# A change to a kernel

A Trainium2 kernel in Tile for eight cores. Each change is traced through the code before it is run; then its result is given, and at the end why.

## The inputs

From the reference program:

~~~python
kernel_name = 'mk_vit_tower_d1_tok_img1024_r4_37e685'
~~~

The reference program's inputs, by name, type and shape, before any split over the cores:

~~~text
x: bfloat16 [64, 3, 96, 96]
L0_tok_W: bfloat16 [256, 768]
L0_tok_b: bfloat16 [256]
L0_tok_cls_token: bfloat16 [1, 1, 256]
L0_tok_pos_enc: bfloat16 [1, 37, 256]
L0_attn_time_mix_k: bfloat16 [256]
L0_attn_time_mix_v: bfloat16 [256]
L0_attn_time_mix_r: bfloat16 [256]
L0_attn_time_decay: bfloat16 [256]
L0_attn_time_first: bfloat16 [256]
L0_attn_Wk: bfloat16 [256, 256]
L0_attn_Wv: bfloat16 [256, 256]
L0_attn_Wr: bfloat16 [256, 256]
L0_attn_Wo: bfloat16 [256, 256]
L0_attn_ln_w: bfloat16 [256]
L0_attn_ln_b: bfloat16 [256]
L0_ffn_w_gate: bfloat16 [704, 256]
L0_ffn_w_up: bfloat16 [704, 256]
L0_ffn_w_down: bfloat16 [256, 704]
~~~

## The kernel

This version passes the check below. Lines that stand in the diff are not repeated here, as marked.

~~~python
import ml_dtypes
import numpy as np
from concourse import mybir
from concourse.masks import make_identity
BF = mybir.dt.bfloat16
F16 = mybir.dt.float16
F32R = mybir.dt.float32r
F32 = mybir.dt.float32
I32 = mybir.dt.int32
I16 = mybir.dt.int16
ALU = mybir.AluOpType
ACTF = mybir.ActivationFunctionType
AX = mybir.AxisListType
NB = 8
T = 37
NT = NB * T
TP = T + 1
NP = NB * TP
D = 256
TILES = [(0, 128), (128, 128), (256, 40)]
CHUNKS = [(0, 128), (128, 128), (256, 96), (352, 128), (480, 128), (608, 96)]
EPS = 1e-5
NUDGE = 1.0 - 2.0**-22
def input_shard_spec():
    rows4 = ("core_b", "hbm")
    allc = ("core_a", "core_b", "hbm")
    return {
        "x": (allc, None, None, None),
        "L0_attn_Wk": (rows4, "core_a"),
        "L0_attn_Wv": (rows4, "core_a"),
        "L0_attn_Wr": (rows4, "core_a"),
        "L0_attn_Wo": (rows4, "core_a"),
        "L0_attn_time_mix_k": ("core_a",),
        "L0_attn_time_mix_v": ("core_a",),
        "L0_attn_time_mix_r": ("core_a",),
        "L0_ffn_w_gate": (rows4, "core_a"),
        "L0_ffn_w_up": (rows4, "core_a"),
        "L0_ffn_w_down": (allc, None),
    }
def kernel(tc, ins, outs):
    nc = tc.nc
    out = outs[0]
    groups = [list(range(8))]
    onehot_np = np.zeros((39, NT), np.float32)
    for b in range(NB):
        for t in range(T):
# ... lines 47 to 55 stand in the diff
        tc.sbuf_pool(name="wk", bufs=3) as wk,
        tc.psum_pool(name="ps", bufs=1) as ps,
    ):
        mm = lambda name, shape=(128, 2, 512), dt=F32: ps.tile(list(shape), dt, name=name, tag="mm2", bufs=3)
        tp = lambda shape, name, dt=BF: ps.tile(shape, dt, name=name, tag="tp", bufs=2)
        bc = lambda ap, n: ap.unsqueeze(2).broadcast_to([ap.shape[0], ap.shape[1], n])
        w_sb = sb.tile([128, 2, 768], BF, name="w_sb")
        x_sb = sb.tile([96, 3, 768], BF, name="x_sb")
        aw = sb.tile([64, 4, 128], BF, name="aw")
        qw = sb.tile([128, 688], BF, name="qw")
        tmix = sb.tile([128, 3], BF, name="tmix")
        pv = sb.tile([128, 8], BF, name="pv")
        posb = sb.tile([39, D], BF, name="posb")
        onehot = sb.tile([39, NT], BF, name="onehot")
        ident = sb.tile([128, 128], BF, name="ident")
        ident32 = sb.tile([128, 128], F32, name="ident32")
        wmop = sb.tile([128, 512], BF, name="wmop")
        man = tc.manual_schedule(engines={ET.PE, ET.Activation, ET.DVE, ET.Pool, ET.SP})
# ... lines 74 to 105 stand in the diff
        zero = sb.tile([128, NP], F32, name="zero")
        mhalf = sb.tile([128, 2], F32, name="mhalf")
        xqz = sb.tile([128, 2, 168], F32R, name="xqz")
        dsnd = sb.tile([128, 6, 32], BF, name="dsnd")
        nc.vector.memset(xTv[:, :, :, 0:1], 0.0)
        xtv = xtT[:, :, 0:NP].rearrange("p k (b t) -> p k b t", t=TP)
        nc.vector.memset(xtv[:, :, :, 0:1].bitcast(F32), 0.0)
        nc.vector.memset(xtT[:, :, NP : NP + 2].bitcast(F32), 0.0)
        nc.vector.memset(mhalf[:], -0.5)
        nc.vector.memset(zero[:], 0.0)
        def warm(k):
            wt = mm("warm")
            for _ in range(k):
                nc.tensor.matmul(wt[:, 0, :], wmop[:, 0:128], wmop[:], start=True, stop=True)
        qmax = sb.tile([128, 43], F32, name="qmax")
        qsc = sb.tile([128, 43], F32, name="qsc")
        qinv = sb.tile([128, 43], F32, name="qinv")
        qx = sb.tile([128, 43, 16], F32, name="qx")
        qm = sb.tile([128, 43, 16], BF, name="qm")
        qt = sb.tile([128, 43, 16], F32, name="qt")
        wq = sb.tile([128, 512], F32, name="wq")
        wqd = sb.tile([128, 176], BF, name="wqd")
# ... lines 128 to 142 stand in the diff
        mixs = sb.tile([128, 2, 3], F32, name="mixs")
        xcs = []
        def xcopy(c):
            xc = wk.tile([96, 6, 128], BF, name="xc")
            nc.vector.tensor_copy(
                xc.rearrange("p n (q e) -> p n q e", e=16),
                x_sb[:, c, :].rearrange("p (q n e) -> p n q e", q=8, e=16),
            )
            xcs.append(xc)
        def xpart(c):
            xtp = tp([128, 6, 96], "xtp")
            for nw in range(6):
                nc.tensor.transpose(xtp[:, nw, :], xcs[c][:, nw, :], ident[0:96, 0:96])
            src = xtp.rearrange("p w (n h b) -> p h b n w", h=2, b=8)
            for h in range(2):
                dst = xTv[:, 2 * c + h, :, 1:].rearrange("p b (n w) -> p b n w", w=6)
                (nc.vector.tensor_copy if h == 0 else nc.scalar.copy)(dst, src[:, h])
        def wpart(hf):
            wtp = mm("wtp", (128, 2, 1024), BF)
            for f in range(6):
# ... lines 163 to 181 stand in the diff
        nc.vector.tensor_copy(mixs[:, 0, :], tmix[:])
        nc.vector.tensor_scalar(mixs[:, 1, :], tmix[:], -1.0, 1.0, ALU.mult, ALU.add)
        for i in range(3):
            for j in range(2):
                if i < 2:
                    nc.vector.tensor_scalar(asnd[:, 2 * i + j], apt[:, i, :], mixs[:, j, i : i + 1], None, ALU.mult)
# ... lines 188 to 194 stand in the diff
                incs.append(
                    cc.remote_dma_broadcast_einops(
                        arcvs[g][:], asnd[:, lo:hi], remote_sem=cc.sems[g], repeat="R p j f -> S p j R f"
                    )
# ... lines 199 to 210 stand in the diff
        dec = sb.tile([128, 2], F32, name="dec")
        dec2 = sb.tile([128, 2], F32, name="dec2")
        decf = sb.tile([128, 2, NP], F32, name="decf")
        nc.scalar.copy(pvf[:], pv[:, 0:6])
        nc.scalar.activation(first[:], pv[:, 6:8], ACTF.Exp)
        nc.scalar.activation(silu1[:], zero[:, 0:1], ACTF.Silu)
        nc.scalar.activation(dec[:], pvf[:, 4:6], ACTF.Tanh, scale=0.5)
# ... lines 218 to 235 stand in the diff
        rrs = [wk.tile([128, 2], F32, name="rr") for _ in range(3)]
        def stat(i):
            nc.vector.bn_stats(sts[i][0 : TILES[i][1]], hs[i])
        def aggr(i):
            n = TILES[i][1]
# ... lines 241 to 247 stand in the diff
        stat(2)
        aggr(1)
        aggr(2)
        xps = [tp([128, NT], "xps", F32) for _ in range(2)]
        for i, (t0, n) in enumerate(TILES):
            xh = wk.tile([128, 256], F32, name="xh")
            nc.vector.tensor_scalar(xh[0:n], hs[i], mvs[i][0:n, 0:1], rrs[i][0:n, 1:2], ALU.subtract, ALU.mult)
            for k in range(2):
                nc.tensor.transpose(xps[k][:, t0 : t0 + n], xh[0:n, k * 128 : k * 128 + 128], ident32[0:n, 0:n])
            if i < 2:
                warm(1)
# ... lines 259 to 274 stand in the diff
            qsc[:, 0:32].rearrange("p (g j) -> p g j", g=4).unsqueeze(3).broadcast_to([128, 4, 8, 16]),
            ALU.mult,
        )
        fsnd = sb.tile([128, 352], F32R, name="fsnd")
        frcv = sb.tile([128, 8, 352], F32R, name="frcv")
        drcv = sb.tile([128, 8, 6, 32], BF, name="drcv")
        def gather_gate_up():
            fpt = tp([128, 4, 88], "fpt", F32)
            for g in range(4):
                nc.tensor.transpose(fpt[:, g, :], wq[0:88, g * 128 : g * 128 + 128], ident32[0:88, 0:88])
            for g in range(2):
                nc.scalar.copy(
                    fsnd[:, g * 176 : g * 176 + 176].rearrange("p (i j) -> p j i", i=16),
                    fpt[:, 2 * g : 2 * g + 2, :].rearrange("p a b -> p (a b)").rearrange("p (j i) -> p j i", i=16),
                )
        krs, vps = [mm("kr0"), None], None
        zT = sb.tile([128, 2, NT], F32R, name="zT")
        v37 = lambda a: a.rearrange("p (b t) -> p b t", t=TP)[:, :, 0:T]
        for m in range(2):
            if m == 1:
                krs[1] = mm("kr1")
            kr = krs[m]
            for i in range(3):
                if i == 2 and m == 0:
                    vps = mm("vps")
                dst = kr[:, i, 0:NP] if i < 2 else vps[:, m, 0:NP]
                for j in range(2):
                    for k in range(2):
                        nc.tensor.matmul(
                            dst,
                            arv[2 * i + j][:, k, 128 * m : 128 * m + 128],
                            xtT[:, k, 1 - j : 1 - j + NP],
                            start=(j == 0 and k == 0),
                            stop=(j == 1 and k == 1),
                        )
            S = wk.tile([128, NP], F32, name="S")
            nc.vector.tensor_tensor_scan(S[:], decf[:, m, :], kr[:, 0, 0:NP], 0.0, ALU.mult, ALU.add)
            G = wk.tile([128, NP], F32, name="G")
            nc.vector.scalar_tensor_tensor(G[:], S[:], first[:, m : m + 1], kr[:, 0, 0:NP], ALU.mult, ALU.add)
            th = wk.tile([128, NP], F32, name="th")
            nc.scalar.activation(th[:], kr[:, 1, 0:NP], ACTF.Tanh, scale=0.5)
            VR = wk.tile([128, NP], F32, name="VR")
            nc.vector.scalar_tensor_tensor(VR[:], th[:], 1.0, vps[:, m, 0:NP], ALU.add, ALU.mult)
            (nc.gpsimd if m == 0 else nc.vector).tensor_tensor(
# ... lines 319 to 371 stand in the diff
            y = ypss[i]
# ... lines 373 to 379 stand in the diff
                hc[0:n], y.rearrange("p (k j i) -> p k i j", k=2, i=16), ACTF.Identity, bias=mv[0:n, 0:1], scale=-1.0
            )
            ve = wk.tile([128, 1], F32, name="ve2")
            rr = wk.tile([128, 1], F32, name="rr2")
            nc.vector.tensor_scalar(ve[0:n], mv[0:n, 1:2], EPS, None, ALU.add)
# ... lines 385 to 428 stand in the diff
            nc.scalar.copy(h2s[i][0:n], ypss[i])
        def gate_up(i):
            if i < 2:
                gps, ups = mm("gps"), mm("ups")
                n = TILES[i][1]
                for w, dst in ((0, gps), (176, ups)):
                    for s in range(2):
                        for k in range(2):
                            nc.tensor.matmul(
                                dst[0:n, s, 0:352],
                                xqTs[i][:, k, 0:n],
                                frcv_v[:, 2 * s : 2 * s + 2, k, w : w + 176],
                                start=(k == 0),
                                stop=(k == 1),
                            )
                return gps[0:n, :, 0:352], ups[0:n, :, 0:352]
            gu = mm("gu2")
            for a, w in ((0, 0), (1, 176)):
                for s in range(2):
                    for k in range(2):
                        nc.tensor.matmul(
                            gu[0:104, a, 0:352],
                            xqz[:, k, 64 - 64 * s : 168 - 64 * s],
                            frcv_v[:, 2 * s : 2 * s + 2, k, w : w + 176],
                            start=(s == 0 and k == 0),
# ... lines 454 to 461 stand in the diff
            p = n if i < 2 else 104
            B = 2 * H
# ... lines 464 to 552 stand in the diff
            (nc.sync, nc.scalar, nc.sync)[i].dma_start(out=of[t0 : t0 + n], in_=orcvs[i][0:n])
~~~

## The check

Each version is built for the chip and then run in the instruction-level simulator with its race detector on. The run must end, and the outputs must be finite and agree with the reference within bounds. A version can fail by a data race, a semaphore race, a deadlock, NaN or inf, wrong values, a read of memory that it has not written, or a refusal by the build. The simulator fills memory that was never written with NaN and refuses most reads of bytes that still belong to an earlier tile. Tile gives a tile its slot at its first write; tiles of one tag take their slots in the order in which the code first writes them, while other ready work may be reordered; a deadlock over slots is found when the kernel is built.

## Change 1, to the kernel above

~~~diff
--- before.py
+++ after.py
@@ -47,9 +47,6 @@
             onehot_np[t, b * T + t] = 1.0
             onehot_np[37 if t else 38, b * T + t] = 1.0
     onehot_d = nc.inline_tensor(onehot_np.astype(ml_dtypes.bfloat16), name="onehotc")
-    def step(g, times=1):
-        for _ in range(times):
-            next(g, None)
     ET = mybir.EngineType
     with (
         tc.sbuf_pool(name="sb", bufs=1) as sb,
@@ -74,32 +71,36 @@
         man.__enter__()
         nc.vector.memset(qw[64:128, 0:512], 0.0)
         nc.vector.memset(wmop[:], 0.0)
+        make_identity(nc, ident32[:])
+        nc.gpsimd.tensor_copy(ident[:], ident32[:])
         xv = ins["x"].rearrange("b c (g q) w -> c g b (q w)", q=8)
         wv = ins["L0_tok_W"][:, :].rearrange("(h p) f -> h p f", p=128)
-        for i, n in enumerate(("gate", "up")):
-            nc.scalar.dma_start(
+        for c in range(3):
+            nc.sync.dma_start(out=x_sb[:, c, :], in_=xv[c])
+        for hf in range(2):
+            nc.scalar.dma_start(out=w_sb[:, hf, :], in_=wv[hf])
+        for eng, (i, n) in ((nc.scalar, (1, "up")), (nc.gpsimd, (0, "gate"))):
+            eng.dma_start(
                 out=qw[0:88, 256 * i : 256 * i + 256].rearrange("p (g c) -> p g c", g=2),
                 in_=ins["L0_ffn_w_" + n][:, :].rearrange("(g p) c -> p g c", g=2),
             )
-        nc.scalar.dma_start(out=w_sb[:, 0, :], in_=wv[0])
-        for c in range(3):
-            nc.sync.dma_start(out=x_sb[:, c, :], in_=xv[c])
-        nc.sync.dma_start(out=w_sb[:, 1, :], in_=wv[1])
         for i, n in enumerate(("Wk", "Wr", "Wv", "Wo")):
             nc.sync.dma_start(out=aw[:, i, :], in_=ins["L0_attn_" + n][:, :])
         nc.sync.dma_start(out=onehot[:], in_=onehot_d[:, :])
+        for i, n in enumerate("krv"):
+            nc.gpsimd.dma_start(
+                out=tmix[:, i : i + 1], in_=ins["L0_attn_time_mix_" + n][:].rearrange("(p o) -> p o", o=1)
+            )
         nc.gpsimd.dma_start(
             out=qw[:, 512:688], in_=ins["L0_ffn_w_down"][:, :].rearrange("r (P f) -> P r f", P=4)
         )
-        make_identity(nc, ident32[:])
-        nc.gpsimd.tensor_copy(ident[:], ident32[:])
-        for i, n in enumerate("krv"):
-            nc.gpsimd.dma_start(
-                out=tmix[:, i : i + 1], in_=ins["L0_attn_time_mix_" + n][:].rearrange("(p o) -> p o", o=1)
-            )
         nc.gpsimd.dma_start(out=posb[0:37, :], in_=ins["L0_tok_pos_enc"][0])
         nc.gpsimd.dma_start(out=posb[37:38, :], in_=ins["L0_tok_b"][:].rearrange("(o d) -> o d", o=1))
         nc.gpsimd.dma_start(out=posb[38:39, :], in_=ins["L0_tok_cls_token"][0])
+        for i, n in enumerate(("ln_w", "ln_b", "time_decay", "time_first")):
+            nc.gpsimd.dma_start(
+                out=pv[:, 2 * i : 2 * i + 2], in_=ins["L0_attn_" + n][:].rearrange("(k p) -> p k", p=128)
+            )
         xT = sb.tile([128, 6, NT], BF, name="xT")
         xTv = xT.rearrange("p f (b t) -> p f b t", t=T)
         xtT = sb.tile([128, 2, NP + 2], F32R, name="xtT")
@@ -128,15 +129,6 @@
         wd2 = sb.tile([32, 4, 176], BF, name="wd2")
         qwv = qw.rearrange("p (b e) -> p b e", e=16)
         C32 = 2.0**22
-        nc.vector.tensor_reduce(qmax[:], qwv, AX.X, ALU.max, apply_absolute_value=True)
-        nc.vector.tensor_scalar(qsc[:], qmax[:], 1.0 / 6.0, 1e-12, ALU.mult, ALU.max)
-        nc.vector.reciprocal(qinv[:], qsc[:])
-        nc.vector.tensor_scalar(qinv[:], qinv[:], NUDGE, None, ALU.mult)
-        nc.gpsimd.tensor_tensor(qx[:], qwv, bc(qinv[:], 16), ALU.mult)
-        for i, n in enumerate(("ln_w", "ln_b", "time_decay", "time_first")):
-            nc.gpsimd.dma_start(
-                out=pv[:, 2 * i : 2 * i + 2], in_=ins["L0_attn_" + n][:].rearrange("(k p) -> p k", p=128)
-            )
         wT = sb.tile([128, 6, 256], BF, name="wT")
         asnd = sb.tile([128, 7, 64], F32R, name="asnd")
         arcvs = [sb.tile([128, j, 8, 64], F32R, name="arcv%d" % i) for i, j in enumerate((2, 2, 3))]
@@ -163,19 +155,19 @@
                 nc.tensor.transpose(
                     wtp[:, 0, f * 128 : f * 128 + 128], w_sb[:, hf, f * 128 : f * 128 + 128], ident[:]
                 )
-            nc.scalar.copy(
+            (nc.scalar.copy if hf == 0 else nc.vector.tensor_copy)(
                 wT[:, :, hf * 128 : hf * 128 + 128], wtp[:, 0, 0:768].rearrange("p (f d) -> p f d", f=6)
             )
-        warm(8)
+        warm(6)
         xcopy(0)
+        xcopy(1)
         xpart(0)
-        wpart(0)
-        xcopy(1)
         xcopy(2)
         xpart(1)
         xpart(2)
+        wpart(0)
         wpart(1)
-        nc.scalar.activation(qm[:], qx[:], ACTF.Abs, scale=C32)
+        warm(2)
         apt = tp([128, 4, 64], "apt")
         for i in range(4):
             nc.tensor.transpose(apt[:, i, :], aw[:, i, :], ident[0:64, 0:64])
@@ -188,7 +180,10 @@
                 else:
                     nc.scalar.activation(asnd[:, 2 * i + j], apt[:, i, :], ACTF.Copy, scale=mixs[:, j, i : i + 1])
         nc.scalar.activation(asnd[:, 6], apt[:, 3, :], ACTF.Copy, scale=0.5)
-        nc.vector.tensor_scalar(qm[:], qm[:], 1.5 * C32, None, ALU.max)
+        nc.vector.tensor_reduce(qmax[:], qwv, AX.X, ALU.max, apply_absolute_value=True)
+        nc.vector.tensor_scalar(qsc[:], qmax[:], 1.0 / 6.0, 1e-12, ALU.mult, ALU.max)
+        nc.vector.reciprocal(qinv[:], qsc[:])
+        nc.vector.tensor_scalar(qinv[:], qinv[:], NUDGE, None, ALU.mult)
         with tc.collective(replica_groups=groups, shared_outs=[a[:] for a in arcvs], sems=3) as cc:
             incs = []
             for g, (lo, hi) in enumerate(((0, 2), (2, 4), (4, 7))):
@@ -199,12 +194,12 @@
                 )
             for g in range(3):
                 cc.wait_inc(cc.sems[g], incs[g], acquire=[arcvs[g][:]])
+        nc.gpsimd.tensor_tensor(qx[:], qwv, bc(qinv[:], 16), ALU.mult)
         arv = [a[:, j].rearrange("p (k P) f -> p k (P f)", k=2) for a in arcvs for j in range(a.shape[1])]
         G_, D_ = (0, 32), (32, 43)
         def round_fp4(lo, hi):
             nc.gpsimd.tensor_tensor(qt[:, lo:hi], qx[:, lo:hi], qm[:, lo:hi], ALU.add)
             nc.gpsimd.tensor_tensor(qx[:, lo:hi], qt[:, lo:hi], qm[:, lo:hi], ALU.subtract)
-        round_fp4(*G_)
         pvf = sb.tile([128, 6], F32, name="pvf")
         first = sb.tile([128, 2], F32, name="first")
         silu1 = sb.tile([128, 1], F32, name="silu1")
@@ -218,18 +213,16 @@
         nc.scalar.activation(dec2[:], dec[:], ACTF.Copy, scale=0.5, bias=0.5)
         for k in range(2):
             nc.scalar.activation(decf[:, k, :], zero[:], ACTF.Identity, bias=dec2[:, k : k + 1])
+        nc.scalar.activation(qm[:], qx[:], ACTF.Abs, scale=C32)
         hs, ha = [], []
         hpa, hpb = mm("hpa"), mm("hpb")
         for i, (t0, n) in enumerate(TILES):
             hs.append((hpa, hpa, hpb)[i][0:n, i % 2, 0:256])
-        for fs in ((0,), (1,), (2,), (3, 4, 5, 6)):
-            for i, (t0, n) in enumerate(TILES):
-                for f in fs:
-                    if f < 6:
-                        nc.tensor.matmul(hs[i], xT[:, f, t0 : t0 + n], wT[:, f, :], start=(f == 0), stop=False)
-                    else:
-                        nc.tensor.matmul(hs[i], onehot[:, t0 : t0 + n], posb[:], start=False, stop=True)
-        warm(6)
+        for i, (t0, n) in enumerate(TILES):
+            for f in range(6):
+                nc.tensor.matmul(hs[i], xT[:, f, t0 : t0 + n], wT[:, f, :], start=(f == 0), stop=False)
+            nc.tensor.matmul(hs[i], onehot[:, t0 : t0 + n], posb[:], start=False, stop=True)
+        warm(5)
         sts = [wk.tile([128, 6], F32, name="st") for _ in range(3)]
         mvs = [wk.tile([128, 2], F32, name="mv") for _ in range(3)]
         ves = [wk.tile([128, 2], F32, name="ve") for _ in range(3)]
@@ -241,7 +234,8 @@
             mv, ve, rr = mvs[i], ves[i], rrs[i]
             nc.vector.bn_aggr(mv[0:n], sts[i][0:n])
             nc.vector.tensor_scalar(ve[0:n, 1:2], mv[0:n, 1:2], 1.0 + EPS, EPS * EPS, ALU.mult, ALU.add)
-            nc.gpsimd.tensor_tensor(rr[0:n, 1:2], ve[0:n, 1:2], mhalf[0:n, 1:2], ALU.pow)
+            nc.vector.tensor_scalar(ve[0:n, 0:1], mv[0:n, 1:2], EPS, None, ALU.add)
+            nc.gpsimd.tensor_tensor(rr[0:n], ve[0:n], mhalf[0:n], ALU.pow)
         stat(0)
         stat(1)
         aggr(0)
@@ -259,16 +253,16 @@
         xpv = [a.rearrange("p (b t) -> p b t", t=T) for a in xps]
         nc.scalar.activation(xtv[:, 1, :, 1:], xpv[1], ACTF.Identity, bias=pvf[:, 3:4], scale=pvf[:, 1:2])
         nc.vector.tensor_scalar(xtv[:, 0, :, 1:], xpv[0], pvf[:, 0:1], pvf[:, 2:3], ALU.mult, ALU.add)
+        nc.vector.tensor_scalar(qm[:], qm[:], 1.5 * C32, None, ALU.max)
         nc.gpsimd.memset(decf.rearrange("p k (b t) -> p k b t", t=TP)[:, :, :, 0:1], 0.0)
         for i, (t0, n) in enumerate(TILES):
             s1 = wk.tile([128, 2], F32, name="s1")
-            nc.gpsimd.tensor_scalar(ves[i][0:n, 0:1], mvs[i][0:n, 1:2], EPS, None, ALU.add)
-            nc.gpsimd.tensor_tensor(rrs[i][0:n, 0:1], ves[i][0:n, 0:1], mhalf[0:n, 0:1], ALU.pow)
             nc.gpsimd.tensor_scalar(s1[0:n, 0:1], rrs[i][0:n, 0:1], 1.0, None, ALU.add)
             nc.gpsimd.tensor_scalar(s1[0:n, 1:2], mvs[i][0:n, 0:1], rrs[i][0:n, 0:1], -1.0, ALU.mult, ALU.mult)
             hat = wk.tile([128, 256], F32, name="hat")
             nc.scalar.activation(hat[0:n], hs[i], ACTF.Identity, bias=s1[0:n, 1:2], scale=s1[0:n, 0:1])
             ha.append(hat)
+        round_fp4(*G_)
         nc.gpsimd.tensor_tensor(
             wq.rearrange("p (g i j) -> p g j i", g=4, i=16),
             qx[:, 0:32, :].rearrange("p (g j) i -> p g j i", g=4),
@@ -319,53 +313,57 @@
                 zT[:, m, :].rearrange("p (b t) -> p b t", t=T), v37(G), v37(VR), ALU.mult
             )
         gather_gate_up()
-        with tc.collective(replica_groups=groups, shared_outs=[frcv[:], drcv[:]], sems=2) as cc:
-            inc = cc.remote_dma_broadcast_einops(frcv[:], fsnd[:], remote_sem=cc.sems[0], repeat="R p f -> S p R f")
-            round_fp4(*D_)
-            nc.gpsimd.tensor_tensor(
-                wqd.rearrange("p (i j) -> p j i", i=16), qx[:, 32:43, :], bc(qsc[:, 32:43], 16), ALU.mult
-            )
-            for P in range(4):
-                nc.sync.dma_start(out=wd2[:, P, :], in_=wqd[32 * P : 32 * P + 32, :])
-            wd2f = wd2.rearrange("p a b -> p (a b)")
-            nc.gpsimd.memset(dsnd[96:128], 0.0)
-            def down_shard():
-                dpt = tp([128, 6, 32], "dpt")
-                for ch in range(6):
-                    o, n = CHUNKS[ch]
-                    nc.tensor.transpose(dpt[0:n, ch, :], wd2f[:, o : o + n], ident[0:32, 0:32])
-                nc.scalar.copy(dsnd[0:96], dpt[0:96])
-                for s in range(2):
-                    nc.scalar.copy(dsnd[96:128, 3 * s : 3 * s + 2], dpt[96:128, 3 * s : 3 * s + 2])
-            hqs = [sb.tile([128, 736 if i < 2 else 384], BF, name="hq%d" % i) for i in range(3)]
-            nc.gpsimd.memset(xqz[:].bitcast(F32), 0.0)
-            for i in range(3):
-                nc.gpsimd.memset(hqs[i][:, 704 if i < 2 else 352 :], 0.0)
-            ypss = []
-            for i, (t0, n) in enumerate(TILES):
-                if i != 1:
-                    yps = mm("yps")
-                y = yps[0:n, i % 2, 0:256]
-                nc.tensor.matmul(y, ident32[0:n, 0:n], ha[i][0:n], start=True, stop=False)
-                for k in range(2):
-                    nc.tensor.matmul(y, zT[:, k, t0 : t0 + n], arv[6][:, k, :], start=False, stop=(k == 1))
-                ypss.append(y)
-            warm(8)
-            down_shard()
-            warm(6)
-            inc2 = cc.remote_dma_broadcast_einops(
-                drcv.rearrange("p r a b -> p r (a b)"),
-                dsnd.rearrange("p a b -> p (a b)"),
-                remote_sem=cc.sems[1],
-                repeat="R p f -> S p R f",
-            )
-            cc.wait_inc(cc.sems[0], inc, acquire=[frcv[:]])
-            cc.wait_inc(cc.sems[1], inc2, acquire=[drcv[:]])
         frcv_v = frcv.rearrange("p (k P) f -> p P k f", k=2)
-        h2s, xqTs = [None] * 3, [None] * 3
+        ocs = [sb.tile([128, 256], BF, name="oc%d" % i) for i in range(3)]
+        orcvs = [sb.tile([128, 8, 256], BF, name="orcv%d" % i) for i in range(3)]
+        col = tc.collective(
+            replica_groups=groups,
+            shared_outs=[frcv[:], drcv[:]] + [orcvs[i][0 : TILES[i][1]] for i in range(3)],
+            sems=5,
+        )
+        cc = col.__enter__()
+        incs = [cc.remote_dma_broadcast_einops(frcv[:], fsnd[:], remote_sem=cc.sems[0], repeat="R p f -> S p R f")]
+        round_fp4(*D_)
+        nc.gpsimd.tensor_tensor(
+            wqd.rearrange("p (i j) -> p j i", i=16), qx[:, 32:43, :], bc(qsc[:, 32:43], 16), ALU.mult
+        )
+        for P in range(4):
+            nc.sync.dma_start(out=wd2[:, P, :], in_=wqd[32 * P : 32 * P + 32, :])
+        wd2f = wd2.rearrange("p a b -> p (a b)")
+        hqs = [sb.tile([128, 736 if i < 2 else 384], BF, name="hq%d" % i) for i in range(3)]
         r6c = sb.tile([128, 2], F32, name="r6c")
+        nc.gpsimd.memset(dsnd[96:128], 0.0)
+        nc.gpsimd.memset(xqz[:].bitcast(F32), 0.0)
+        for i in range(3):
+            nc.gpsimd.memset(hqs[i][:, 704 if i < 2 else 352 :], 0.0)
         nc.gpsimd.memset(r6c[:, 0:1], 1.0 / 6.0)
         nc.gpsimd.memset(r6c[:, 1:2], -NUDGE)
+        def down_shard():
+            dpt = tp([128, 6, 32], "dpt")
+            for ch in range(6):
+                o, n = CHUNKS[ch]
+                nc.tensor.transpose(dpt[0:n, ch, :], wd2f[:, o : o + n], ident[0:32, 0:32])
+            nc.scalar.copy(dsnd[0:96], dpt[0:96])
+            for s in range(2):
+                nc.scalar.copy(dsnd[96:128, 3 * s : 3 * s + 2], dpt[96:128, 3 * s : 3 * s + 2])
+            incs.append(
+                cc.remote_dma_broadcast_einops(
+                    drcv.rearrange("p r a b -> p r (a b)"),
+                    dsnd.rearrange("p a b -> p (a b)"),
+                    remote_sem=cc.sems[1],
+                    repeat="R p f -> S p R f",
+                )
+            )
+        ypss = []
+        for i, (t0, n) in enumerate(TILES):
+            if i != 1:
+                yps = mm("yps")
+            ypss.append(yps[0:n, i % 2, 0:256])
+            nc.tensor.matmul(ypss[i], ident32[0:n, 0:n], ha[i][0:n], start=True, stop=False)
+        for i, (t0, n) in enumerate(TILES):
+            for k in range(2):
+                nc.tensor.matmul(ypss[i], zT[:, k, t0 : t0 + n], arv[6][:, k, :], start=False, stop=(k == 1))
+        h2s, xqTs = [None] * 3, [None] * 3
         def ln2(i):
             t0, n = TILES[i]
             eng = nc.gpsimd if i == 2 else nc.vector
@@ -373,7 +371,7 @@
             st = wk.tile([128, 6], F32, name="st2")
             mv = wk.tile([128, 2], F32, name="mv2")
             nc.vector.bn_stats(st[0:n], y)
-            yield
+            yield "stats"
             nc.vector.bn_aggr(mv[0:n], st[0:n])
             hc = wk.tile([128, 2, 16, 8], F32, name="hc")
             nc.scalar.activation(
@@ -385,44 +383,45 @@
             nc.gpsimd.tensor_tensor(rr[0:n], ve[0:n], mhalf[0:n, 0:1], ALU.pow)
             r6 = wk.tile([128, 2], F32, name="r6")
             nc.gpsimd.tensor_tensor(r6[0:n], rr[0:n].broadcast_to([n, 2]), r6c[0:n], ALU.mult)
-            yield
+            yield "aggr"
             bm = wk.tile([128, 2, 8], F32, name="bm")
             nc.vector.tensor_reduce(
                 bm[0:n], hc[0:n].rearrange("p k i j -> p k j i"), AX.X, ALU.max, apply_absolute_value=True
             )
-            yield
+            yield "red"
             sc = wk.tile([128, 2, 8], F32, name="sc")
             iv = wk.tile([128, 2, 8], F32, name="iv")
             nc.vector.tensor_scalar(sc[0:n], bm[0:n], r6[0:n, 0:1], 1e-12, ALU.mult, ALU.max)
-            yield
+            yield "sc"
             nc.vector.reciprocal(iv[0:n], sc[0:n])
-            yield
+            yield "rec"
             nc.vector.tensor_scalar(iv[0:n], iv[0:n], r6[0:n, 1:2], None, ALU.mult)
-            yield
+            yield "iv"
             bci = lambda a: a.unsqueeze(2).broadcast_to([n, 2, 16, 8])
             xn = wk.tile([128, 2, 16, 8], F32, name="xn")
             M = wk.tile([128, 2, 16, 8], BF, name="M")
             eng.tensor_tensor(xn[0:n], hc[0:n], bci(iv[0:n]), ALU.mult)
+            yield "xn"
             nc.scalar.activation(M[0:n], xn[0:n], ACTF.Abs, scale=C32)
-            yield
+            yield "abs"
             nc.vector.tensor_scalar(M[0:n], M[0:n], 1.5 * C32, None, ALU.max)
-            yield
+            yield "max"
             eng.tensor_tensor(xn[0:n], xn[0:n], M[0:n], ALU.add)
-            yield
+            yield "add"
             eng.tensor_tensor(xn[0:n], xn[0:n], M[0:n], ALU.subtract)
-            yield
+            yield "sub"
             xq = wk.tile([128, 2, 16, 8], F32, name="xq")
             eng.tensor_tensor(xq[0:n], xn[0:n], bci(sc[0:n]), ALU.mult)
             xqp = tp([128, 2, 128], "xqp", F32)
             for k in range(2):
                 nc.tensor.transpose(xqp[:, k, 0:n], xq[0:n, k].rearrange("p i j -> p (i j)"), ident32[0:n, 0:n])
+            yield "xq"
             if i < 2:
-                xqT = sb.tile([128, 2, 128], F32R, name="xqT_%d" % i)
-                nc.scalar.copy(xqT[:, :, 0:n], xqp[:, :, 0:n])
-                xqTs[i] = xqT
+                xqTs[i] = sb.tile([128, 2, 128], F32R, name="xqT_%d" % i)
+                nc.scalar.copy(xqTs[i][:, :, 0:n], xqp[:, :, 0:n])
             else:
                 nc.scalar.copy(xqz[:, :, 64 : 64 + n], xqp[:, :, 0:n])
-            yield
+            yield "copy"
         def keep_h2(i):
             n = TILES[i][1]
             h2s[i] = sb.tile([128, 256], F32, name="h2_%d" % i)
@@ -454,8 +453,6 @@
                             stop=(s == 1 and k == 1),
                         )
             return gu[0:104, 0:1, 0:352], gu[0:104, 1:2, 0:352]
-        ocs = [sb.tile([128, 256], BF, name="oc%d" % i) for i in range(3)]
-        orcvs = [sb.tile([128, 8, 256], BF, name="orcv%d" % i) for i in range(3)]
         def ffn(i):
             t0, n = TILES[i]
             H = 2 if i < 2 else 1
@@ -464,89 +461,89 @@
             gv, uv = gate_up(i)
             sg = sb.tile([128, H, 352], F32, name="sg%d" % i)
             nc.scalar.activation(sg[0:p], gv, ACTF.Silu)
-            yield
+            yield "gu"
             hh = sb.tile([128, B, 16, 11], F32, name="hh%d" % i)
             nc.vector.tensor_tensor(hh[0:p].rearrange("p (a c) i j -> p a (c i j)", a=H), sg[0:p], uv, ALU.mult)
-            yield
+            yield "hh"
             bm = sb.tile([128, B, 11], F32, name="hbm%d" % i)
             nc.vector.tensor_reduce(
                 bm[0:p], hh[0:p].rearrange("p a i j -> p a j i"), AX.X, ALU.max, apply_absolute_value=True
             )
-            yield
+            yield "red"
             sc = sb.tile([128, B, 11], F32, name="hsc%d" % i)
             iv = sb.tile([128, B, 11], F32, name="hiv%d" % i)
             scb = sb.tile([128, B, 11], BF, name="hscb%d" % i)
             nc.vector.tensor_scalar(sc[0:p], bm[0:p], 1.0 / 6.0, 1e-12, ALU.mult, ALU.max)
-            yield
+            yield "sc"
             nc.vector.reciprocal(iv[0:p], sc[0:p])
             nc.gpsimd.tensor_copy(scb[0:p], sc[0:p])
-            yield
-            bci = lambda a: a.unsqueeze(2).broadcast_to([p, B, 16, 11])
+            yield "rec"
             xn = sb.tile([128, B, 16, 11], F16, name="hxn%d" % i)
             M = sb.tile([128, B, 16, 11], BF, name="hM%d" % i)
-            if i < 2:
-                bx = lambda a, b: iv[0:p, a:b].unsqueeze(2).broadcast_to([p, b - a, 16, 11])
-                nc.gpsimd.tensor_tensor(xn[0:p, 3:4], hh[0:p, 3:4], bx(3, 4), ALU.mult)
-                nc.vector.tensor_tensor(xn[0:p, 0:3], hh[0:p, 0:3], bx(0, 3), ALU.mult)
-            else:
-                nc.gpsimd.tensor_tensor(xn[0:p], hh[0:p], bci(iv[0:p]), ALU.mult)
+            bx = lambda v, a, b: v[0:p, a:b].unsqueeze(2).broadcast_to([p, b - a, 16, 11])
+            cut = 3 if i < 2 else 0
+            nc.gpsimd.tensor_tensor(xn[0:p, cut:B], hh[0:p, cut:B], bx(iv, cut, B), ALU.mult)
+            if cut:
+                nc.vector.tensor_tensor(xn[0:p, 0:cut], hh[0:p, 0:cut], bx(iv, 0, cut), ALU.mult)
+            yield "xn"
             nc.scalar.activation(M[0:p], xn[0:p], ACTF.Abs, scale=512.0)
-            yield
+            yield "abs"
             nc.vector.tensor_scalar(M[0:p], M[0:p], 768.0, None, ALU.max)
-            yield
+            yield "max"
             nc.vector.tensor_tensor(xn[0:p], xn[0:p], M[0:p], ALU.add)
-            yield
+            yield "add"
             nc.vector.tensor_tensor(xn[0:p], xn[0:p], M[0:p], ALU.subtract)
-            yield
+            yield "sub"
             hq = hqs[i]
             hqv = hq[0:p, 0 : B * 176].rearrange("p (a i j) -> p a i j", a=B, i=16)
-            nc.vector.tensor_tensor(hqv, xn[0:p], bci(scb[0:p]), ALU.mult)
+            nc.vector.tensor_tensor(hqv, xn[0:p], bx(scb, 0, B), ALU.mult)
             C = 3 * H
             hqp = tp([128, C, 128], "hqp%d" % i)
             for ch in range(C):
                 o = CHUNKS[ch][0]
                 nc.tensor.transpose(hqp[:, ch, 0:p], hq[0:p, o : o + 128], ident[0:p, 0:p])
+            yield "hq"
             hqT = sb.tile([128, C, 128], BF, name="hqT%d" % i)
             (nc.scalar.copy if i < 2 else nc.vector.tensor_copy)(hqT[:, :, 0:p], hqp[:, :, 0:p])
+            yield "copy"
             d = tp([128, 256], "dps%d" % i, F32)
             nc.tensor.matmul(d[0:n], ident32[0:n, 0:n], h2s[i][0:n], start=True, stop=False)
             for ch in range(6):
                 K = CHUNKS[ch][1]
                 lhs = hqT[0:K, ch, 0:n] if i < 2 else hqT[0:K, ch % 3, 64 * (ch // 3) : 64 * (ch // 3) + n]
                 nc.tensor.matmul(d[0:n], lhs, drcv[0:K, :, ch, :], start=False, stop=(ch == 5))
-            yield
+            yield "down"
             (nc.scalar.copy if i < 2 else nc.vector.tensor_copy)(ocs[i][0:n], d[0:n])
-            yield
-        L = [ln2(i) for i in range(3)]
-        F = [ffn(i) for i in range(3)]
-        A0, A1, A2 = L
-        KEEP = [15, 17, 19]
-        B0, B1, B2 = F
-        order = [
-            A0, A1, A0, A2, A1, A2,
-            A0, A0, A1, A0, A1, A0, A1, A0, A1, A2, A1, A0, A0, A2, A0, A2, A0, A2,
-            A2, B0, A1, A1, A2, A1, A1, B1, A2, A2, A2,
-            B0, B0, B0, B1, B0, B0, B2, B1, B0, B0, B1, B0, B1, B0, B1, B2, B2, B1, B1, B2, B1, B2, B1,
-            B2, B0, B2, B2, B2, B2, B1, B2,
-        ]
-        for k, g in enumerate(order):
-            step(g)
-            if k in KEEP:
-                keep_h2(KEEP.index(k))
-        for g in L + F:
-            assert next(g, None) is None
-        with tc.collective(
-            replica_groups=groups, shared_outs=[orcvs[i][0 : TILES[i][1]] for i in range(3)], sems=3
-        ) as cc:
-            incs = []
-            for i, (t0, n) in enumerate(TILES):
-                incs.append(
-                    cc.remote_dma_broadcast_einops(
-                        orcvs[i][0:n], ocs[i][0:n], remote_sem=cc.sems[i], repeat="R p f -> S p R f"
-                    )
+            incs.append(
+                cc.remote_dma_broadcast_einops(
+                    orcvs[i][0:n], ocs[i][0:n], remote_sem=cc.sems[2 + i], repeat="R p f -> S p R f"
                 )
-            for i, (t0, n) in enumerate(TILES):
-                cc.wait_inc(cc.sems[i], incs[i], acquire=[orcvs[i][0:n]])
+            )
+            yield "oc"
+        lane = {"A%d" % i: ln2(i) for i in range(3)} | {"B%d" % i: ffn(i) for i in range(3)}
+        def go(text):
+            for tok in text.split():
+                g, st = tok.split(".")
+                got = next(lane[g])
+                assert got == st, (tok, got)
+        go("A0.stats A1.stats A0.aggr A2.stats A1.aggr A2.aggr")
+        warm(18)
+        go("A0.red A0.sc A1.red A0.rec A1.sc A0.iv A1.rec A0.xn A0.abs A1.iv A1.xn A1.abs")
+        keep_h2(0)
+        keep_h2(1)
+        go("A2.red A0.max A0.add A2.sc A0.sub A2.rec A0.xq A0.copy A2.iv A2.xn A1.max A1.add")
+        warm(1)
+        go("A2.abs B0.gu")
+        keep_h2(2)
+        go("A1.sub A1.xq A1.copy A2.max A2.add B1.gu A2.sub A2.xq A2.copy")
+        down_shard()
+        warm(6)
+        go("B0.hh B0.red B0.sc B1.hh B0.rec B0.xn B0.abs B2.gu B1.red B0.max B0.add B1.sc B0.sub B1.rec B0.hq")
+        go("B1.xn B1.abs B0.copy B0.down B2.hh B2.red B1.max B2.sc B2.rec B2.xn B1.add B1.sub B2.abs B0.oc")
+        go("B1.hq B1.copy B2.max B2.add B2.sub B2.hq B1.down B2.copy B2.down B1.oc B2.oc")
+        for k, dst in enumerate([frcv[:], drcv[:]] + [orcvs[i][0 : TILES[i][1]] for i in range(3)]):
+            cc.wait_inc(cc.sems[k], incs[k], acquire=[dst])
+        col.__exit__(None, None, None)
         man.__exit__(None, None, None)
         of = out.rearrange("b t d -> (b t) d").rearrange("(r n) d -> n r d", r=8)
         for i, (t0, n) in enumerate(TILES):
~~~

### Trace

1. Hunks in order.
- `step` is deleted.
- Input DMAs move between the sync, scalar and gpsimd queues; `make_identity` and the `pv` loads move up.
- The `qmax`/`qsc`/`qinv` chain moves past the attention sends. `qx`, the `qm` Abs, the `qm` max and `round_fp4(*G_)` move later.
- `wpart(1)` evacuates on VectorE. The warm counts and the order of `xcopy`, `xpart` and `wpart` change.
- The token matmuls run tile by tile.
- `aggr` computes both columns of `ve` and `rr`.
- The second and third collectives become one, `col`, with five semaphores. `down_shard` sends `drcv` itself, the `oc` stage sends `orcvs`, and all five `wait_inc` calls move to the end.
- The generators yield names and `go` drives them.

2. Stage names. For A0 the `go` strings give stats, aggr, red, sc, rec, iv, xn, abs, max, add, sub, xq, copy, which is the yield order of `ln2`. A1 and A2 read the same. B0 gives gu, hh, red, sc, rec, xn, abs, max, add, sub, hq, copy, down, oc; B1 and B2 match it. No assertion fires.

3. List indices. `incs` starts with the `frcv` send at index 0, `down_shard` appends index 1, and `B0.oc`, `B1.oc`, `B2.oc` append 2, 3 and 4. The final loop pairs k with `[frcv, drcv, orcv0, orcv1, orcv2]`, so each increment meets its own semaphore.

4. Quantiser chain. VectorE writes `qinv`, then Pool writes `qx`, ACT writes `qm` by Abs, VectorE raises `qm`, and Pool runs `round_fp4(*G_)`. Does ACT block anything Pool needs first? The Abs needs only `qx`, which Pool issues before `rr` and `s1`. VectorE reaches the max after the `xtv` write, and Pool rounds after `s1`. The chain is acyclic. `qsc` is written before the `wq` product reads it.

5. `rr`. `nc.gpsimd.tensor_tensor(rr[0:n], ve[0:n], mhalf[0:n], ALU.pow)` reads two columns. Column 1 of `ve` comes from the old line, column 0 from the new `ve[0:n, 0:1]` line, and `mhalf` is [128, 2] of -0.5. All three are in SBUF, so the Trainium skill's PSUM page rule against GpSimd touching PSUM is not met.

6. `mm2` slots: three tiles of 4 KiB, two banks each. Late first writes run yps A, yps B, warm(18), warm(1), gps0, ups0, gps1, ups1, warm(6), gu2. Can gps0 need yps B, whose reader `keep_h2(2)` sits after `B0.gu` on ACT?
With strict rotation it would. The code already excludes rotation: after `hpa` and `hpb` the transpose loop writes two warm tiles while `hpa` is still needed by `hat`, and `hat` follows the ACT read of `xps`, which needs the transposes behind those warms. Slots must therefore come from whichever is free.
At `B0.gu` yps A is free through `keep_h2(0)` and `keep_h2(1)`, and a warm slot is free. gps1 and ups1 take the slots that the first Silu and `keep_h2(2)` free, and warm(6) and gu2 take free ones. No cycle.

7. `tp` slots: two. xqp0 is copied before xqp1, and xqp1 before xqp2; `dpt` takes a free one. hqp0 is copied in `B0.copy`, and d0 is read in `B0.oc` before `B1.hq`. hqp1 is copied before hqp2 is written, d1 takes the free slot, and d2 comes after `B2.copy`. No cycle here either.

8. Moved waits. Previously `cc.wait_inc(cc.sems[0], inc, acquire=[frcv[:]])` and its `drcv` twin stood before the generators ran. Now the only such calls are `cc.wait_inc(cc.sems[k], incs[k], acquire=[dst])`, after the last `go`. Who reads the two buffers before that?
`B0.gu` issues matmuls with `frcv_v[:, 2 * s : 2 * s + 2, k, w : w + 176]` as the moving operand. First trip: s=0, k=0, w=0, reading received columns 0 to 175 of ranks 0 and 1. `B1.gu` and `B2.gu` do the same. `B0.down` reads `drcv[0:K, :, ch, :]` for ch 0 to 5, as do `B1.down` and `B2.down`. All six stages come earlier in the text than any wait.

9. Does something else order those reads after the remote writes? The local chain is `fsnd` copy, send, remote landing, then `sems[0]`. TensorE consumes `xqTs[0]`, which derives from `ypss`, `zT` and `arv`. None of those depends on `frcv`. `xqTs[0]` says nothing about whether the seven other cores have delivered, and a core's own send completing says nothing about arrivals from peers.
The Trainium skill's DMA page states that the ordering available is the completion semaphore reaching its full count, and that nothing orders DMAs across the sixteen engines. No matmul in `gate_up` names `sems[0]`.

10. Could the late `wait_inc` be moved ahead of the matmuls at build time? Its `acquire=[frcv[:]]` takes over bytes that the matmuls read earlier in the text, so the tracked dependence points from those reads to the wait. The block also runs under `tc.manual_schedule` naming PE, Activation, DVE, Pool and SP. Hoisting would reverse that dependence, and no printed line asks for it. The internals of the collective object are not printed; what shows is that the passing order placed each acquire before the first read.

11. Does timing hide it? The `frcv` send precedes the whole LN2 chain and warm(18), so its bytes may have landed by `B0.gu`. `drcv` leaves in `down_shard`, later, and is first read in `B0.down`. Even if both landed in time, the accesses stay unordered, which the race detector looks for. If they were late, the reads would meet unwritten NaN bytes.

12. `orcvs`. They are read only by the output DMAs after `col.__exit__`, behind their waits. The sends read `ocs[i]` after the copy that writes it. That part closes.

13. Weighing. Slots, stage names, indices and the quantiser order close. The open fault is the unordered read of `frcv` by the `B0.gu` matmuls against remote writes, followed by the same on `drcv`. It holds on every schedule and would be met first at `frcv`; a read of unwritten bytes or a builder refusal are lesser possibilities. The forecast is a data race, with doubt only about whether the collective orders such reads by means not printed.

Verdict before the run: it fails with a data race (chance of passing: 24 in 100).

### Result

The version failed with a data race.

~~~text
concourse.bass_interp.WorkerRaceCondition: Worker process crashed during simulation: 2 (exit code 1), 3 (exit code 1), 4 (exit code 1), 6 (exit code 1), 8 (exit code 1)
Worker 2 raised bass_rust.RaceCondition: Multi-core race on frcv_370: prior op issued by core 1, current op issued by core 1 (detected on core 1)
READ(frcv_370) without proper synchronization with prior op WRITE(frcv_370) that updates collective_3_88 to 2, but this READ only waited on collective_3_88 >= 0.
Prior Instruction I-433 :  PL RemoteDMABroadcastHostgenTriggerAnt wait:S[monotonic_255]>=R[Pool_monotonic_255_cnt] out=[dt.float32r@frcv_370_set:[[2816, 128], [1, 2816]]] in=[dt.float32r@fsnd_369_set:[[352, 128], [1, 352]]] contiguous_bytes=1408 remote_sem=104 remote_sem_name=collective_3_88 local_sem_update=SyncUpdate(sync_type='semaphore', id=130, ant_name='DMAHOSTGEN1_88', update_mode='sem-add-imm', update_value=16, update_reg=None) src_stride_d=0 src_stride_i=262144 src_stride_j=0 dst_stride_s=1408 dst_stride_i=262144 dst_stride_j=0 dim_i=128 dim_j=1 dst_shared=False cce=0 cce_dtype=0 repl [cut]
Current Instruction I-571 :  PE Matmult wait:S[Activation_88]>=31 out=[dt.float32@gps_569_set:[[1024, 128], [1, 352]]] in=[dt.float32r@frcv_370_set:[[2816, 128], [352, 2], [1, 176]], dt.float32r@xqT_0_558_set:[[256, 128], [1, 128]]] start_tensor_calc=True stop_tensor_calc=False tile_size=(128, 128) tile_position=(0, 0)  layer=timed_kernel
Prior Instruction Traceback:
File "kernel.py", line 325, in kernel
incs = [cc.remote_dma_broadcast_einops(frcv[:], fsnd[:], remote_sem=cc.sems[0], repeat="R p f -> S p R f")]
~~~

## Trying a fix

Step 8 found it: I-571, the first `gps` matmul of `B0.gu`, reads `frcv_370` waiting on `collective_3_88 >= 0`; the prior write I-433 updates it to 2. Later reads alone obey an acquire, so `frcv` and likewise `drcv` need theirs before `B0.gu` and `B0.down`.

~~~diff
--- before.py
+++ after.py
@@ -534,14 +534,16 @@
         go("A2.red A0.max A0.add A2.sc A0.sub A2.rec A0.xq A0.copy A2.iv A2.xn A1.max A1.add")
         warm(1)
+        cc.wait_inc(cc.sems[0], incs[0], acquire=[frcv[:]])
         go("A2.abs B0.gu")
         keep_h2(2)
         go("A1.sub A1.xq A1.copy A2.max A2.add B1.gu A2.sub A2.xq A2.copy")
         down_shard()
+        cc.wait_inc(cc.sems[1], incs[1], acquire=[drcv[:]])
         warm(6)
         go("B0.hh B0.red B0.sc B1.hh B0.rec B0.xn B0.abs B2.gu B1.red B0.max B0.add B1.sc B0.sub B1.rec B0.hq")
         go("B1.xn B1.abs B0.copy B0.down B2.hh B2.red B1.max B2.sc B2.rec B2.xn B1.add B1.sub B2.abs B0.oc")
         go("B1.hq B1.copy B2.max B2.add B2.sub B2.hq B1.down B2.copy B2.down B1.oc B2.oc")
-        for k, dst in enumerate([frcv[:], drcv[:]] + [orcvs[i][0 : TILES[i][1]] for i in range(3)]):
-            cc.wait_inc(cc.sems[k], incs[k], acquire=[dst])
+        for i in range(3):
+            cc.wait_inc(cc.sems[2 + i], incs[2 + i], acquire=[orcvs[i][0 : TILES[i][1]]])
         col.__exit__(None, None, None)
         man.__exit__(None, None, None)
~~~

Both declarations now follow their sends and precede every read, so TensorE waits for all eight senders. Each of the five semaphores is still announced once. They execute nothing by default, so the calls themselves do not hold Pool. The `frcv` send needs no `B0.gu` result and the `drcv` send no `B0.down` result, so no cycle across cores appears. The remaining risk is a second fault among the reordered stages, or in sends issued after a declaration in one collective. Chance of passing: 83 in 100.

The patched version passed the check.

The run confirms that the two declarations moved ahead of the first reads end the race on `frcv` and leave no other fault that the check finds; the patched version was not run on a chip. It cures the fault and adds no order beyond it, and no part of the change is given up but the place of these two declarations. The `drcv` line was not tested alone. "Later reads alone obey an acquire" is false: later writes of the buffer wait too.

## Why change 1 failed

A `cc.wait_inc` executes nothing by default: it makes this core's later reads and writes of the `acquire` buffers wait for the count. A read earlier in the text gets no wait. That rule comes from the tools. Before the change, the `sems[0]` and `sems[1]` calls stood before the generators ran and protected these reads.

On a chip the harm is real: the matmul can multiply bytes not yet delivered. That outcome was not run.

The trace in hindsight. Step 8 decided it, counting six reading stages before any wait; step 9 closed the alternatives. Step 10 is right that the late `wait_inc` is not moved ahead of the matmuls: the call executes nothing by default, and a read earlier in the text gets no wait from it. That step also left the collective's unprinted internals open; the result settles the doubt. Step 1 is false in saying that the `qmax`/`qsc`/`qinv` chain moves past the attention sends: it moves past the `asnd` writes and stands before the `with tc.collective` block that sends them; `qx`, which uses its result, follows that block. Nothing in the verdict rests on this. The `drcv` reads named as a second fault were not reported, but they had the same gap; the patched version places the `sems[1]` call right after `down_shard()`, ahead of `B0.down`, so it lacks that fault. The slot reasoning of step 6 agrees with builds that reached simulation.

To carry over. When collectives are merged or their `cc.wait_inc` calls moved, check for each `acquire` buffer that the call stands in the text before the first read or write of that buffer that must follow the arrival, including those inside generator stages.
